# A change to a kernel

A Trainium2 kernel in raw Bass. Each change is traced through the code before it is run; then its result is given, and at the end why.

## The inputs

From the reference program:

~~~python
kernel_name = 'mk_gps_d1_gnn_r8_11a605'
~~~

The reference program's inputs, by name, type and shape:

~~~text
x: float32 [6250, 256]
src: int32 [106250]
dst: int32 [106250]
edge_attr_3: float32 [106250, 3]
L0_gnn_W: float32 [256, 256]
L0_gnn_a_src: float32 [8, 32]
L0_gnn_a_dst: float32 [8, 32]
L0_gnn_edge_W: float32 [256, 3]
L0_gnn_edge_b: float32 [256]
L0_gnn_bias: float32 [256]
L0_mix_W_qkv: float32 [256, 768]
L0_mix_b_qkv: float32 [768]
L0_mix_W_out: float32 [256, 256]
L0_mix_b_out: float32 [256]
L0_ffn_Wr: float32 [256, 8]
L0_ffn_br: float32 [8]
L0_ffn_ln_g: float32 [8, 256]
L0_ffn_ln_b: float32 [8, 256]
L0_ffn_W1: float32 [8, 256, 1024]
L0_ffn_b1: float32 [8, 1024]
L0_ffn_W2: float32 [8, 1024, 256]
L0_ffn_b2: float32 [8, 256]
~~~

## The kernel

This version passes the check below. Parts that the changes do not touch are left out, as marked.

~~~python
from contextlib import ExitStack
import numpy as np
import concourse.bass as bass
from concourse import mybir
F32 = mybir.dt.float32
I32 = mybir.dt.int32
BF16 = mybir.dt.bfloat16
ALU = mybir.AluOpType
ACT = mybir.ActivationFunctionType
AX = mybir.AxisListType
P = 128
N = 6250
C = 256
NT = -(-N // P)
NP = NT * P
LAST = N - (NT - 1) * P
HEADS, HD = 8, 32
E = 106250
EG = -(-E // P)
EP = EG * P
ROW = C + 2 * HEADS
REC = 32
CAP = 36
GS = 4
GMAX = CAP // GS
FRONT = 4
SO = 8
DC = 64
X = 8
FH = 1024
FT = 256
# ... lines 32 to 35 left out
class Chain:
    def __init__(self, eng, sem, per=0):
        self.eng, self.sem, self.per, self.base, self.k = eng, sem, per, 0, 0
    def tile(self, t):
        self.base, self.k = t * self.per, 0
    def end(self):
        assert self.k == self.per, self.k
    def step(self, ins):
        ins.then_inc(self.sem, 1)
        self.k += 1
    def wait(self):
        self.eng.wait_ge(self.sem, self.base + self.k)
    def run(self, ins):
        self.step(ins)
        self.wait()
def after(eng, sem, value):
    if not isinstance(value, int) or value > 0:
        eng.wait_ge(sem, value)
def gate(eng, sem, value, passed):
    after(eng, sem, value)
    eng.sem_inc(passed, 1)
# ... lines 57 to 61 left out
def steps(eng, n, step, ring=2):
# ... lines 63 to 70 left out
def bc(ap, axis, n):
    shape = list(ap.shape)
    shape.insert(axis, n)
    return ap.unsqueeze(axis).to_broadcast(shape)
def at_tile(buf, t):
    return buf[:, bass.ds(t, 1), :].rearrange("p a c -> p (a c)")
# ... lines 77 to 83 stand in the diff
    v.wait_ge(mm, 1)
    ch.run(v.tensor_copy(tot, total[:, 0:c]))
    if pad is not None:
        pad(tot)
    ch.run(v.tensor_tensor_scan(off, ones[:, 0:c], tot, 0.0, ALU.mult, ALU.add))
# ... lines 89 to 102 stand in the diff
    ys = nc.dram_tensor("ys", [FMAX * FT, C], F32).ap()
    with ExitStack() as top:
        def sb(name, shape, dt=F32, ctx=top):
            return ctx.enter_context(nc.sbuf_tensor(name, shape, dt))
        def sem(name, ctx=top):
            return ctx.enter_context(nc.semaphore(name))
        def recycled(names, ctx):
            made = [nc.alloc_semaphore(name=name) for name in names]
            def clear():
                nc.clear_and_free_semaphores(made)
                nc.all_engine_barrier()
            ctx.callback(clear)
            return made
        psum = top.enter_context(nc.psum_tensor("psum", [P, 8 * 512], F32))
        bank = [psum[:, 512 * i:512 * i + 512] for i in range(8)]
        ident = sb("ident", [P, P])
        tri = sb("tri", [P, P])
        ones = sb("ones", [P, P])
        iota = sb("iota", [P, P])
        eps = sb("eps", [P, 1])
# ... lines 123 to 129 stand in the diff
        over = sb("over", [P, 1], I32)
        mask = sb("mask", [P, NT, CAP])
        ew = sb("ew", [P, 4, C], BF16)
# ... lines 133 to 136 left out
        passed = sem("passed")
        with ExitStack() as ph:
# ... lines 139 to 152 left out
            cen = sb("cen", [P, 6], ctx=ph)
            erow = sb("erow", [P, C], ctx=ph)
            esel = sb("esel", [P, 3], ctx=ph)
# ... lines 156 to 191 stand in the diff
                                         (bvc[:], bv_in), (wout[:], wout_in.rearrange(rows, p=P)), (bout[:], bout_in),
                                         (gbias[:], gbias_in), (whs[:, :, 0:C], whT_in.rearrange(rows, p=P)),
# ... lines 194 to 225 stand in the diff
                                          start=(o == 0), stop=(o == 1), skip_group_check=True)
                        for o in range(2):
                            pe.matmul(bank[1][:, 0:C], bvrep[:, o, :], wout[:, o, :], start=(o == 0), stop=(o == 1),
                                      skip_group_check=True)
                        for ic in range(2):
                            for o in range(2):
# ... lines 232 to 272 stand in the diff
                        ch.run(v.tensor_scalar(cen[:], cen[:], -1.0 / C, None, ALU.mult))
                        for o in range(2):
                            for a in range(2):
                                ch.step(v.tensor_scalar(wqk[:, o, a, :], wqk[:, o, a, :], cen[:, 2 * o + a:2 * o + a + 1], None, ALU.add))
                            ch.step(v.tensor_scalar(bqk[:, o, :], bqk[:, o, :], cen[:, 4 + o:5 + o], None, ALU.add))
# ... lines 278 to 283 stand in the diff
                        ch.run(v.tensor_copy(epart[:, 2, :], erest[:]))
                        ch.run(v.tensor_scalar(erest[:], epart[:, 0, :], esel[:, 0:1], None, ALU.mult))
# ... lines 286 to 290 left out
                        v.wait_ge(prep_mm, 1)
                        ch.step(v.tensor_copy(wmo[:].rearrange("p o c -> p (o c)"), bank[0][:]))
                        ch.step(v.tensor_copy(whs[:, :, C:ROW], bank[2][:, 0:32].rearrange("p (o c) -> p o c", o=2)))
# ... lines 294 to 335 stand in the diff
                        gi = info[:, :, 0]
                        ch.run(v.tensor_scalar(slots, dmax[:], float(GS + 1), float(CAP), ALU.max, ALU.min))
                        ch.run(v.tensor_scalar(groups, slots, float(GS - 1), None, ALU.add))
# ... lines 339 to 368 left out
                        slot = bc(iota[:, 0:CAP], 1, NT)
                        past = onehot[:, 0:NT * CAP].rearrange("p (t s) -> p t s", t=NT)
                        ch.step(v.tensor_tensor(mask[:], slot, bc(lead, 2, CAP), ALU.is_lt))
# ... lines 372 to 424 stand in the diff
                tab = sb("tab", [P, 2, ROW], ctx=nd)
                qk = sb("qk", [P, 2, 2, C], ctx=nd)
# ... lines 427 to 437 left out
                c_ln, c_post, c_act, c_end = (sem(s, nd) for s in ("c_ln", "c_post", "c_act", "c_end"))
                ld_x, x_ready, var_ready, sd_ready, xn_ready, xt_mm, xt_ready, q_mm, h_mm, m_mm = (
                    sem(s, nd) for s in ("ld_x", "x_ready", "var_ready", "sd_ready", "xn_ready", "xt_mm",
                                         "xt_ready", "q_mm", "h_mm", "m_mm"))
                qk_ready, k2_ready, q4_ready, k2n_ready, k4_ready, g_mm, q2n_ready, m_added = (
                    sem(s, nd) for s in ("qk_ready", "k2_ready", "q4_ready", "k2n_ready", "k4_ready", "g_mm",
                                         "q2n_ready", "m_added"))
                tab_ready, zero_ready, ss_ready, rs_ready, gt_ready, kv_mm = (
                    sem(s, nd) for s in ("tab_ready", "zero_ready", "ss_ready", "rs_ready", "gt_ready", "kv_mm"))
                st_zero = sem("st_zero", nd)
                st_tab = [sem(f"st_tab{i}", nd) for i in range(2)]
                st_q = [sem(f"st_q{i}", nd) for i in range(2)]
                XT, QP, HP, MP, GP, CP = bank[0], bank[1], bank[2], bank[3], bank[4], bank[5]
                with nc.Block() as block:
                    @block.sync
                    def _(sp):
                        v3 = x[0:(NT - 1) * P, :].rearrange("(t p) c -> p t c", p=P)
                        for a in range(4):
                            sp.dma_start(xm[:, 12 * a:12 * a + 12, :], v3[:, 12 * a:12 * a + 12, :]).then_inc(ld_x, 16)
                        sp.wait_ge(x_ready, 1)
                        sp.dma_start(xm[0:LAST, NT - 1, :], x[(NT - 1) * P:N, :]).then_inc(ld_x, 16)
                        sp.wait_ge(zero_ready, 1)
                        sp.dma_start(xs.rearrange("(r p) c -> p r c", p=P), bc(zero[:, 0:C], 1, (FMAX + 2) * FT // P)).then_inc(st_zero, 16)
                        sp.dma_start(ys.rearrange("(r p) c -> p r c", p=P), bc(zero[:, 0:C], 1, FMAX * FT // P)).then_inc(st_zero, 16)
                        def store(t, b):
                            after(sp, tab_ready, t + 1)
                            sp.dma_start(table[bass.ds(t * P, P), :], tab[:, b, :]).then_inc(st_tab[b], 16)
                            after(sp, q2n_ready, t + 1)
                            sp.dma_start(q2d[bass.ds(t * P, P), :], q2r[:, b, :]).then_inc(st_q[b], 16)
# ... lines 467 to 473 left out
                    def _(pe):
# ... lines 475 to 477 left out
                        def project(t, b):
                            after(pe, xn_ready, t + 1)
                            after(pe, xt_ready, t)
                            for o in range(2):
                                mm = pe.transpose(XT[:, P * o:P * o + P], xn[:, b, P * o:P * o + P], ident[:])
                            mm.then_inc(xt_mm, 1)
                            for ps, w, width, free, done in (
# ... lines 485 to 489 left out
                                for o in range(2):
                                    mm = pe.matmul(ps[:, 0:width], xT[:, b, P * o:P * o + P], w[:, o, :],
                                                   start=(o == 0), stop=(o == 1))
                                mm.then_inc(done, 1)
                        def sums(t, b, n):
                            after(pe, k2n_ready, t + 1)
                            after(pe, k4_ready, t + 1)
                            for o in range(2):
# ... lines 498 to 501 left out
                                mm = pe.matmul(CP[:, 2 + o:3 + o], k4[0:n, b, P * o:P * o + P], ones[0:n, 0:1],
                                               start=False, stop=False, skip_group_check=True)
                            mm.then_inc(g_mm, 1)
                        def step(t, b):
                            if not (isinstance(t, int) and t == NT):
                                project(t, b)
                            if not (isinstance(t, int) and t == 0):
                                sums(t - 1, 1 - b, LAST if isinstance(t, int) and t == NT else P)
                        steps(pe, NT + 1, step)
                        pe.wait_ge(gt_ready, 1)
                        for cb in range(2):
                            for o in range(2):
                                mm = pe.matmul(XT[:, C * cb:C * cb + C], gts[:, o, P * cb:P * cb + P], wmo[:, o, :],
# ... lines 515 to 517 left out
                    def _(act):
                        def first(t, b):
# ... lines 520 to 536 left out
                        def step(t, b):
                            if not (isinstance(t, int) and t == NT):
                                first(t, b)
                            if not (isinstance(t, int) and t == 0):
                                squares(t - 1, 1 - b)
# ... lines 542 to 589 left out
                        def step(t, b):
                            if not (isinstance(t, int) and t == NT):
                                first(t, b)
                            if not (isinstance(t, int) and t == 0):
                                second(t - 1, 1 - b)
# ... lines 595 to 609 left out
        with ExitStack() as ed:
# ... lines 611 to 628 left out
            with ExitStack() as eb:
# ... lines 630 to 639 left out
                RT = [bank[4].bitcast(BF16), bank[5].bitcast(BF16)]
                AC = [bank[6], bank[7]]
# ... lines 642 to 653 left out
                    def _(sp):
                        def store(t, b):
                            after(sp, oo_ready, t + 1)
                            sp.dma_start(aggs[bass.ds(t * P, P), :], oo[:, b, :]).then_inc(st_oo[b], 16)
                        steps(sp, NT, store)
                        sp.wait_ge(st_oo[0], 16 * 25)
                        sp.wait_ge(st_oo[1], 16 * 24)
# ... lines 661 to 874 left out
                    def _(sp):
                        def tile(t, j):
                            sp.dma_start(oo[:, 0, :], aggs[bass.ds(t * P, P), :]).then_inc(ld_row, 16)
                            after(sp, row_done, j + 1)
                            sp.dma_start(aggs[bass.ds(t * P, P), :], oo[:, 1, :]).then_inc(st_row, 16)
                            after(sp, st_row, 16 * j + 16)
                            sp.sem_inc(passed, 1)
                        over_tiles(sp, tile)
# ... lines 883 to 916 left out
                    def _(act):
                        def chunk(q):
                            after(act, turned, q + 1)
                            act.copy(recT[:, 0, 0:SG, :].rearrange("p k e -> p (k e)"), RT[0][:, 0:SG * P]).then_inc(rec_ready, 1)
                            after(act, al_ready, q + 1)
                            act.activation(pr[:, 0, 0:(SO + 1) * HEADS], al[:, 0, 0:(SO + 1) * HEADS], ACT.Exp).then_inc(exp_ready, 1)
                        over_tiles(act, lambda t, j: over_chunks(act, t, chunk))
# ... lines 924 to 992 left out
        with ExitStack() as ro:
# ... lines 994 to 1008 left out
            both = sb("both", [P, X * NT], ctx=ro)
# ... lines 1010 to 1027 left out
            QT, MX, UT, LG = bank[0], bank[1], bank[2], bank[3]
            with nc.Block() as block:
                @block.sync
                def _(sp):
                    sp.dma_start(wr[:], wr_in.rearrange("(o p) c -> p o c", p=P)).then_inc(ld_wr, 16)
                    sp.dma_start(br[:], br_in).then_inc(ld_wr, 16)
                    def load(t, b):
                        after(sp, q_mm, t - 1)
                        sp.dma_start(qrow[:, b, :], q2d[bass.ds(t * P, P), :]).then_inc(ld_q[b], 16)
                    steps(sp, NT, load)
# ... lines 1038 to 1078 left out
                    def step(t, b):
                        if not (isinstance(t, int) and t == NT):
                            mix(t, b)
                        if not (isinstance(t, int) and t == 0):
                            router(t - 1, 1 - b)
# ... lines 1084 to 1089 left out
                def _(act):
                    def first(t, b):
# ... lines 1092 to 1102 left out
                    def step(t, b):
                        if not (isinstance(t, int) and t == NT):
                            first(t, b)
                        if not (isinstance(t, int) and t == 0):
                            second(t - 1, 1 - b)
# ... lines 1108 to 1118 left out
                def _(v):
                    ln = Chain(v, c_ln, 6)
                    def first(t, b):
# ... lines 1122 to 1148 left out
                    def step(t, b):
                        if not (isinstance(t, int) and t == NT):
                            first(t, b)
                        if not (isinstance(t, int) and t == 0):
                            second(t - 1, 1 - b)
# ... lines 1154 to 1157 left out
                    top, tmp = small[:, 1, :], small[:, 2, :]
# ... lines 1159 to 1163 left out
                    v.sem_inc(ex_in, 1)
# ... lines 1165 to 1184 left out
                    v.sem_inc(cnt_ready, 1)
                    def pad(tot):
# ... lines 1187 to 1190 left out
                        ch.run(v.tensor_copy(tot, int_a[:]))
                        ch.run(v.tensor_tensor_scan(small[:, 3, 0:X], ones[:, 0:X], tot, 0.0, ALU.mult, ALU.add))
                        ch.run(v.tensor_copy(xinfo[:, X, 0:1], small[:, 3, X - 1:X]))
# ... lines 1194 to 1200 stand in the diff
                        ch.run(v.tensor_reduce(tmp, over(hot[:]), AX.X, ALU.add))
                        ch.run(v.tensor_copy(xplace[:, :, k], tmp))
                    v.sem_inc(place_ready, 1)
        with ExitStack() as ff:
# ... lines 1205 to 1214 left out
            ld_b, ld_xr, x_mm, xt_ready, h_mm, gelu_done, y_mm, y_out, y_stored, st_y, w_used, y_free, y_rows = (
                sem("f_" + s, ff) for s in ("ld_b", "ld_xr", "x_mm", "xt_ready", "h_mm", "gelu_done", "y_mm", "y_out",
                                            "y_stored", "st_y", "w_used", "y_free", "y_rows"))
            ld_w = [sem(f"f_ld_w{i}", ff) for i in range(2)]
            FM = FH // P
            HB = bank[1:5]
# ... lines 1221 to 1223 left out
            with nc.Block() as block:
                @block.sync
                def _(sp):
                    def rows(i):
                        return xs[bass.ds(i * FT, FT), :].rearrange("(r p) c -> p r c", p=P)
                    sp.sem_inc(y_stored, 1)
                    sp.dma_start(xr[:], rows(0)).then_inc(ld_xr, 16)
                    for dst, src in ((fb1[:], b1_in), (fb2[:].rearrange("p e c -> p (e c)"), b2_in), (lng[:], lng_in),
                                     (lnb[:], lnb_in)):
                        sp.dma_start(dst, src).then_inc(ld_b, 16)
# ... lines 1234 to 1236 left out
                    with sp.Fori(0, n) as i:
# ... lines 1238 to 1240 left out
                        sp.dma_start(ys[bass.ds(i * FT, FT), :].rearrange("(r p) c -> p r c", p=P), yo[:]).then_inc(st_y, 16)
                        after(sp, st_y, (i + 1) * 16)
                        sp.sem_inc(y_stored, 1)
# ... lines 1244 to 1246 left out
                def _(pool):
                    for e in range(X):
                        after(pool, w_used, e - 1)
                        pool.dma_start(fw1[:, e % 2, :, :], w1[e].rearrange("(o p) f -> p o f", p=P)).then_inc(ld_w[e % 2], 16)
                        pool.dma_start(fw2[:, e % 2, :, :], w2[e].rearrange("(m p) c -> p m c", p=P)).then_inc(ld_w[e % 2], 16)
                @block.tensor
                def _(pe):
                    def turn(i):
                        after(pe, ld_xr, (i + 1) * 16)
                        for o in range(2):
                            for r in range(2):
                                mm = pe.transpose(bank[0][:, FT * o + P * r:FT * o + P * r + P], xr[:, r, P * o:P * o + P], ident[:])
                        mm.then_inc(x_mm, 1)
                    turn(0)
                    for e in range(X):
                        n, before = tiles_of(pe, e)
                        pe.wait_ge(ld_w[e % 2], 32 * (e // 2 + 1))
                        with pe.Fori(0, n) as c:
                            i = pe.snap(before + c)
                            after(pe, xt_ready, i + 1)
                            for m in range(FM):
                                after(pe, gelu_done, i * FM + m + 1)
                                for o in range(2):
                                    mm = pe.matmul(HB[m % 4][:, 0:FT], fw1[:, e % 2, o, P * m:P * m + P], xT[:, o, :],
# ... lines 1271 to 1273 left out
                            for r in range(2):
                                if r == 0:
                                    after(pe, y_free, i + 1)
                                for m in range(FM):
                                    if r == 0:
                                        after(pe, gelu_done, i * FM + m + 5)
                                    mm = pe.matmul(bank[5 + r][:, 0:C], hT[:, m, P * r:P * r + P], fw2[:, e % 2, m, :],
# ... lines 1281 to 1284 left out
                def _(act):
                    act.sem_inc(gelu_done, 4)
                    act.wait_ge(ld_b, 64)
                    for e in range(X):
                        n, before = tiles_of(act, e)
                        with act.Fori(0, n) as c:
                            i = act.snap(before + c)
                            for m in range(FM):
                                after(act, h_mm, i * FM + m + 1)
                                act.activation(hT[:, m, :], HB[m % 4][:, 0:FT], ACT.Gelu,
                                               bias=fb1[:, FM * e + m:FM * e + m + 1]).then_inc(gelu_done, 1)
                @block.vector
                def _(v):
# ... lines 1298 to 1335 left out
                def _(pool):
                    def fetch(t, b):
                        after(pool, o_ready, t - R + 1)
                        pool.tensor_copy(cidx[:, b, :], at_tile(xplace, t)).then_inc(c_pool, 1)
                        gate(pool, c_pool, t + 1, passed)
                        for k in range(2):
                            pool.indirect_dma_start(yrow[:, b, k, :], None, ys,
                                                    bass.IndirectOffsetOnAxis(ap=cidx[:, b, k:k + 1], axis=0)).then_inc(ld_y[b], 16)
                    steps(pool, NT, fetch, R)
# ... lines 1345 to 1353 left out
                    def step(t, b):
                        after(v, st_o[b], 4 * (t - b))
                        add(t, b)
                    steps(v, NT, step, R)
                @block.sync
                def _(sp):
                    def store(t, b):
                        after(sp, o_ready, t + 1)
                        if isinstance(t, int) and t == NT - 1:
                            sp.dma_start(out[t * P:N, :], orow[0:LAST, b, :]).then_inc(st_o[b], 16)
                        else:
                            sp.dma_start(out[bass.ds(t * P, P), :], orow[:, b, :]).then_inc(st_o[b], 16)
                    steps(sp, NT, store, R)
                    for b in range(R):
                        sp.wait_ge(st_o[b], 16 * (NT // R + (b < NT % R)))
# ... lines 1369 to 1375 left out
        pad = np.full((EP - E,) + v.shape[1:], fill, v.dtype)
# ... lines 1377 to 1413 left out
~~~

## The check

Each version is built for the chip and then run in the instruction-level simulator with its race detector on. The run must end, and the outputs must be finite and agree with the reference within bounds. A version can fail by a data race, a semaphore race, a deadlock, NaN or inf, wrong values, a read of memory that it has not written, or a refusal by the build. The simulator fills memory that was never written with NaN and refuses most reads of bytes that still belong to an earlier tile.

## Change 1, to the kernel above

~~~diff
--- before.py
+++ after.py
@@ -77,7 +77,7 @@
 def places(v, ch, mm, onehot, scan, small, below, total, ones, classes, pad):
     c = classes
     cnt, tot, off, row = small[:, 0, 0:c], small[:, 4, 0:c], small[:, 5, 0:c], small[:, 6, 0:c]
-    ch.run(v.tensor_tensor_scan(scan[:], ones[:, 0:1].to_broadcast([P, onehot.shape[1]]), onehot[:], 0.0,
+    ch.run(v.tensor_tensor_scan(scan, ones[:, 0:1].to_broadcast([P, onehot.shape[1]]), onehot, 0.0,
                                 ALU.mult, ALU.add))
     ch.run(v.tensor_tensor_scan(row, ones[:, 0:c], cnt, 0.0, ALU.mult, ALU.add))
     ch.run(v.tensor_tensor(row, row, cnt, ALU.subtract))
@@ -89,14 +89,13 @@
     ch.run(v.tensor_tensor(off, off, tot, ALU.subtract))
     ch.run(v.tensor_tensor(off, off, row, ALU.subtract))
     ch.run(v.scalar_tensor_tensor(out=off, in0=below[:, 0:c], scalar=-1.0, in1=off, op0=ALU.add, op1=ALU.add))
-    s3 = scan[:].rearrange("p (c t) -> p c t", c=c)
+    s3 = scan.rearrange("p (c t) -> p c t", c=c)
     ch.run(v.tensor_tensor(s3, s3, bc(off, 2, onehot.shape[1] // c), ALU.add))
 def gps_kernel(nc, x, dst_i, src_i, attr, wqk_in, bqk_in, wvT_in, bv_in, wout_in, bout_in, gbias_in, whT_in,
                wh_in, asd_in, erow_in, wr_in, br_in, lng_in, lnb_in, w1, b1_in, w2, b2_in,
                ident_in, tri_in, sel_in, iota_in, node_in, out):
     table = nc.dram_tensor("table", [NP, ROW], F32).ap()
     recs = nc.dram_tensor("recs", [EP + FRONT, REC], BF16).ap()
-    meta = nc.dram_tensor("meta", [NP, 4], I32).ap()
     q2d = nc.dram_tensor("q2d", [NP, C], F32).ap()
     aggs = nc.dram_tensor("aggs", [NP, C], F32).ap()
     xs = nc.dram_tensor("xs", [(FMAX + 2) * FT, C], F32).ap()
@@ -123,7 +122,7 @@
         xm = sb("xm", [P, NT, C])
         kvo = sb("kvo", [P, 2, C])
         degs = sb("degs", [P, NT])
-        metas = sb("metas", [P, NT, 4], I32)
+        metas = sb("metas", [P, NT, 2], I32)
         place_i = sb("place_i", [P, NT], I32)
         fetch = sb("fetch", [P, NT + 1, 2], I32)
         info = sb("info", [P, NT, 6], I32)
@@ -156,36 +155,62 @@
             epart = sb("epart", [P, 3, C], BF16, ctx=ph)
             erest = sb("erest", [P, C], ctx=ph)
             with ExitStack() as hs:
-                zero_bf = sb("zero_bf", [P, 512], BF16, ctx=hs)
-                iota_bf = sb("iota_bf", [P, P], BF16, ctx=hs)
-                dsti = sb("dsti", [P, EG], I32, ctx=hs)
-                part_i = sb("part_i", [P, EG], I32, ctx=hs)
-                dlo = sb("dlo", [P, EG], ctx=hs)
-                dhi = sb("dhi", [P, EG], ctx=hs)
-                oh_lo = sb("oh_lo", [P, 3, P], BF16, ctx=hs)
-                oh_hi = sb("oh_hi", [P, 3, NT], BF16, ctx=hs)
+                BL = EG // 3
+                RG = EG // 3
+                part = xm[:].rearrange("p t c -> p (t c)")
+                FIT = NT * C // BL
+                rows_a = part.bitcast(I32)[:, 0:FIT * BL].rearrange("p (t s) -> p t s", t=FIT)
+                rows_b = sb("rows_b", [P, NT - FIT, BL], I32, ctx=hs)
+                def node_row(t):
+                    return rows_a[:, t, :] if t < FIT else rows_b[:, t - FIT, :]
+                onehot = part[:, 0:DC * NT]
+                scan = part[:, DC * NT:2 * DC * NT]
+                bndi = sb("bndi", [P, 3], I32, ctx=hs)
+                bndf = sb("bndf", [P, 3], ctx=hs)
+                diag = sb("diag", [P, 3, P], ctx=hs)
+                bnd = sb("bnd", [P, 3 * P], ctx=hs)
+                below = sb("below", [P, 3 * P], ctx=hs)
+                nodes = sb("nodes", [P, NT], I32, ctx=hs)
+                nodef = sb("nodef", [P, NT], ctx=hs)
+                shift = sb("shift", [P, P], ctx=hs)
+                wrap = sb("wrap", [P, P], ctx=hs)
+                wcol = sb("wcol", [P, 2], ctx=hs)
+                blk = sb("blk", [P, NT], ctx=hs)
+                blki = sb("blki", [P, NT], I32, ctx=hs)
+                fine = sb("fine", [P, NT], ctx=hs)
+                first = sb("first", [P, NT + 1], ctx=hs)
                 deg = sb("deg", [P, NT], ctx=hs)
                 small = sb("small", [P, 8, DC], ctx=hs)
-                nodes = sb("nodes", [P, NT], I32, ctx=hs)
-                msrc = sb("msrc", [P, NT, 5], I32, ctx=hs)
-                mstage = sb("mstage", [P, 4, 5], I32, ctx=hs)
+                posi = sb("posi", [P, NT], I32, ctx=hs)
+                poslo = sb("poslo", [P, NT], ctx=hs)
+                poshi = sb("poshi", [P, NT], ctx=hs)
+                hot_hi = sb("hot_hi", [P, NT, NT], ctx=hs)
+                vals = sb("vals", [P, NT, 3, NT], ctx=hs)
                 dmax = sb("dmax", [P, NT], ctx=hs)
-                onehot = sb("onehot", [P, DC * NT], ctx=hs)
-                scan = sb("scan", [P, DC * NT], ctx=hs)
-                (ld_const, ld_w, ld_edge, dve_c, pe_c, act_c, pool_c, prep_ready, prep_mm, oh_lo_ready, oh_hi_ready, oh_used,
-                 hist_done, iota_ready, hi_ready, deg_ready, deg_mm, cnt_ready, cnt_mm, msrc_ready, degs_ready, dmax_ready,
-                 meta_in) = recycled(
-                    ("ld_const", "ld_w", "ld_edge", "t_dve", "t_pe", "t_act", "t_pool", "prep_ready", "prep_mm", "oh_lo_ready",
-                     "oh_hi_ready", "oh_used", "hist_done", "iota_ready", "hi_ready", "deg_ready", "deg_mm", "cnt_ready",
-                     "cnt_mm", "msrc_ready", "degs_ready", "dmax_ready", "meta_in"), hs)
-                st_meta = recycled([f"st_meta{i}" for i in range(4)], hs)
+                att = sb("att", [P, EG, 3], ctx=hs)
+                srci = sb("srci", [P, EG], I32, ctx=hs)
+                rest = sb("rest", [P, RG, 3], ctx=hs)
+                rec = sb("rec", [P, RG, REC], BF16, ctx=hs)
+                hot_lo = part[:, 0:NT * P].rearrange("p (t e) -> p t e", t=NT)
+                recs_v = recs[FRONT:FRONT + EP, :].rearrange("(p g) c -> p g c", p=P)
+                (ld_const, ld_bnd, ld_w, ld_att, dve_c, act_c, bnd_ready, bnd_mm, blk_ready, prep_ready, prep_mm,
+                 rec_split, rec_copied, st_rec, st_front) = recycled(
+                    ("ld_const", "ld_bnd", "ld_w", "ld_att", "t_dve", "t_act", "bnd_ready", "bnd_mm", "blk_ready",
+                     "prep_ready", "prep_mm", "rec_split", "rec_copied", "st_rec", "st_front"), hs)
+                (first_ready, next_mm, cnt_ready, cnt_mm, vals_ready, hot_ready, meta_mm, degs_ready, dmax_ready) = recycled(
+                    ("first_ready", "next_mm", "cnt_ready", "cnt_mm", "vals_ready", "hot_ready", "meta_mm",
+                     "degs_ready", "dmax_ready"), hs)
+                NC = 7
+                ld_rows = recycled([f"ld_rows{i}" for i in range(NC)], hs)
                 with nc.Block() as block:
                     @block.sync
                     def _(sp):
-                        for dst, src in ((ident, ident_in), (tri, tri_in), (iota, iota_in), (esel, sel_in),
-                                         (nodes, node_in)):
+                        sp.dma_start(bndi[:], dst_i.rearrange("p (k s) -> p k s", s=BL)[:, :, 0],
+                                     allow_slow_non_contiguous=True).then_inc(ld_bnd, 16)
+                        for dst, src in ((nodes, node_in), (ident, ident_in), (tri, tri_in), (iota, iota_in), (esel, sel_in)):
                             sp.dma_start(dst[:], src).then_inc(ld_const, 16)
-                        sp.dma_start(dsti[:], dst_i).then_inc(ld_edge, 16)
+                        sp.dma_start(att[:], attr).then_inc(ld_att, 16)
+                        sp.dma_start(srci[:], src_i).then_inc(ld_att, 16)
                         rows = "(o p) c -> p o c"
                         for dst, src in ((wqk[:].rearrange("p o a c -> p o (a c)"), wqk_in.rearrange(rows, p=P)),
                                          (bqk[:].rearrange("p a c -> p (a c)"), bqk_in), (wvT[:], wvT_in.rearrange(rows, p=P)),
@@ -194,32 +219,28 @@
                                          (wh[:], wh_in.rearrange(rows, p=P)), (asd[:], asd_in.rearrange(rows, p=P)),
                                          (erow[:], erow_in)):
                             sp.dma_start(dst, src).then_inc(ld_w, 16)
-                        for j in range(4):
-                            sp.wait_ge(st_meta[j], 16 * (NT // 4 + (j < NT % 4)))
-                        sp.dma_start(metas[:], meta.rearrange("(t p) c -> p t c", p=P)).then_inc(meta_in, 16)
+                        for k in range(3):
+                            sp.wait_ge(rec_copied, k + 1)
+                            if k == 0:
+                                sp.dma_start(recs[0:FRONT, :], rec[0:FRONT, 0, :]).then_inc(st_front, 16)
+                            sp.dma_start(recs_v[:, RG * k:RG * k + RG, :], rec[:]).then_inc(st_rec, 16)
+                        sp.wait_ge(st_rec, 48)
                     @block.gpsimd
                     def _(pool):
-                        pool.wait_ge(msrc_ready, 1)
-                        def place(t, j, n):
-                            if n is not None:
-                                gate(pool, st_meta[j], n, passed)
-                            pool.tensor_copy(mstage[:, j, :], msrc[:, bass.ds(t, 1), :].rearrange("p a c -> p (a c)")).then_inc(pool_c, 1)
-                            gate(pool, pool_c, t + 1, passed)
-                            pool.indirect_dma_start(meta, bass.IndirectOffsetOnAxis(ap=mstage[:, j, 4:5], axis=0),
-                                                    mstage[:, j, 0:4], None).then_inc(st_meta[j], 16)
-                        for j in range(4):
-                            place(j, j, None)
-                        with pool.Fori(1, NT // 4) as i:
-                            for j in range(4):
-                                place(4 * i + j, j, 16 * i)
-                        for j in range(NT % 4):
-                            place(NT - NT % 4 + j, j, 16 * (NT // 4))
+                        blocks = dst_i.rearrange("p (k s) -> (p k) s", s=BL)
+                        for t in range(NT):
+                            if t % NC == 0:
+                                pool.wait_ge(blk_ready, t // NC + 1)
+                            pool.indirect_dma_start(node_row(t), None, blocks,
+                                                    bass.IndirectOffsetOnAxis(ap=blki[:, t:t + 1], axis=0)).then_inc(ld_rows[t // NC], 16)
                         pool.wait_ge(degs_ready, 1)
                         pool.partition_all_reduce(dmax[:], degs[:], P, bass.bass_isa.ReduceOp.max).then_inc(dmax_ready, 1)
                     @block.tensor
                     def _(pe):
+                        pe.wait_ge(bnd_ready, 1)
+                        pe.matmul(bank[3][:, 0:3 * P], ones[:], diag[:].rearrange("p k e -> p (k e)"), start=True,
+                                  stop=True).then_inc(bnd_mm, 1)
                         pe.wait_ge(prep_ready, 1)
-                        pe.wait_ge(ld_w, 16 * 11)
                         for ic in range(2):
                             for o in range(2):
                                 pe.matmul(bank[0][:, C * ic:C * ic + C], wvT[:, o, P * ic:P * ic + P], wout[:, o, :],
@@ -232,41 +253,59 @@
                                 mm = pe.matmul(bank[2][:, 16 * ic:16 * ic + 16], wh[:, o, P * ic:P * ic + P], asd[:, o, :],
                                                start=(o == 0), stop=(o == 1), skip_group_check=True)
                         mm.then_inc(prep_mm, 1)
-                        pe.matmul(bank[3][:, 0:NT], zero_bf[:, 0:P], zero_bf[:, 0:NT], start=True, stop=False,
-                                  skip_group_check=True)
-                        with pe.Fori(0, EG // 3) as i:
-                            for j in range(3):
-                                g = 3 * i + j
-                                pe.wait_ge(oh_hi_ready, g + 1)
-                                pe.wait_ge(oh_lo_ready, g + 1)
-                                pe.matmul(bank[3][:, 0:NT], oh_lo[:, j, :], oh_hi[:, j, :], start=False, stop=False,
-                                          skip_group_check=True).then_inc(oh_used, 1)
-                        pe.matmul(bank[3][:, 0:NT], zero_bf[:, 0:P], zero_bf[:, 0:NT], start=False, stop=True,
-                                  skip_group_check=True).then_inc(hist_done, 1)
-                        pe.wait_ge(deg_ready, 1)
-                        pe.matmul(bank[4][:, 0:NT], tri[:], deg[:], start=True, stop=True)
-                        pe.matmul(bank[5][:, 0:NT], ones[:], deg[:], start=True, stop=True).then_inc(deg_mm, 1)
+                        pe.wait_ge(first_ready, 1)
+                        pe.matmul(bank[4][:, 0:NT], shift[:], first[:, 0:NT], start=True, stop=False)
+                        pe.matmul(bank[4][:, 0:NT], wrap[:], first[:, 1:NT + 1], start=False, stop=True).then_inc(next_mm, 1)
                         pe.wait_ge(cnt_ready, 1)
                         pe.matmul(bank[6][:, 0:DC], tri[:], small[:, 0, :], start=True, stop=True)
                         pe.matmul(bank[7][:, 0:DC], ones[:], small[:, 0, :], start=True, stop=True).then_inc(cnt_mm, 1)
+                        pe.wait_ge(vals_ready, 1)
+                        for t in range(NT):
+                            if t % NC == 0:
+                                pe.wait_ge(hot_ready, t // NC + 1)
+                            mm = pe.matmul(bank[5][:, 0:3 * NT], hot_lo[:, t, :], vals[:, t, :, :].rearrange("p a e -> p (a e)"),
+                                           start=(t == 0), stop=(t == NT - 1))
+                        mm.then_inc(meta_mm, 1)
+                    @block.scalar
+                    def _(act):
+                        ch = Chain(act, act_c)
+                        for k in range(3):
+                            act.wait_ge(rec_split, 2 * k + 1)
+                            for j in (1, 2):
+                                ch.run(act.copy(rec[:, :, 9 * j:9 * j + 9], rec[:, :, 0:9]))
+                            act.wait_ge(rec_split, 2 * k + 2)
+                            act.sem_inc(rec_copied, 1)
                     @block.vector
                     def _(v):
                         ch = Chain(v, dve_c)
-                        v.sem_inc(oh_used, 3)
                         ch.step(v.memset(ones[:], 1.0))
                         ch.step(v.memset(eps[:], LN_EPS))
-                        ch.step(v.memset(zero_bf[:], 0.0))
-                        ch.run(v.memset(ew[:], 0.0))
+                        ch.run(v.memset(first[:], float(E)))
                         v.wait_ge(ld_const, 16 * 5)
+                        v.wait_ge(ld_bnd, 16)
+                        ch.step(v.tensor_copy(nodef[:], nodes[:]))
+                        ch.run(v.tensor_copy(bndf[:], bndi[:]))
+                        for k in range(3):
+                            ch.step(v.tensor_scalar(diag[:, k, :], ident[:], bndf[:, k:k + 1], None, ALU.mult))
                         ch.step(v.tensor_copy(ident_bf[:], ident[:]))
-                        ch.run(v.tensor_copy(iota_bf[:], iota[:]))
-                        v.sem_inc(iota_ready, 1)
-                        v.wait_ge(ld_edge, 16)
-                        ch.run(v.tensor_scalar(part_i[:], dsti[:], 7, None, ALU.logical_shift_right))
-                        ch.run(v.tensor_copy(dhi[:], part_i[:]))
-                        v.sem_inc(hi_ready, 1)
-                        ch.run(v.tensor_scalar(part_i[:], dsti[:], 127, None, ALU.bitwise_and))
-                        ch.run(v.tensor_copy(dlo[:], part_i[:]))
+                        ch.step(v.tensor_scalar(wcol[:, 0:1], nodef[:, 0:1], -1.0, None, ALU.add))
+                        ch.run(v.tensor_scalar(wcol[:, 1:2], nodef[:, 0:1], 0.0, float(P + 4), ALU.is_equal, ALU.mult))
+                        v.sem_inc(bnd_ready, 1)
+                        ch.step(v.tensor_scalar(shift[:], iota[:], wcol[:, 0:1], None, ALU.is_equal))
+                        ch.run(v.tensor_scalar(wcol[:, 1:2], wcol[:, 1:2], -5.0, None, ALU.add))
+                        ch.step(v.tensor_scalar(wrap[:], iota[:], wcol[:, 1:2], None, ALU.is_equal))
+                        v.wait_ge(bnd_mm, 1)
+                        ch.run(v.tensor_copy(bnd[:], bank[3][:, 0:3 * P]))
+                        for c in range(NT // NC):
+                            ts = slice(NC * c, NC * c + NC)
+                            for t in range(NC * c, NC * c + NC):
+                                ch.step(v.tensor_scalar(below[:], bnd[:], nodef[:, t:t + 1], None, ALU.is_lt, ALU.add,
+                                                        accum_out=blk[:, t:t + 1]))
+                            ch.wait()
+                            ch.run(v.tensor_scalar(blk[:, ts], blk[:, ts], -1.0, 0.0, ALU.add, ALU.max))
+                            ch.run(v.tensor_copy(blki[:, ts], blk[:, ts]))
+                            v.sem_inc(blk_ready, 1)
+                        ch.step(v.memset(ew[:], 0.0))
                         v.wait_ge(ld_w, 16 * 11)
                         ch.step(v.tensor_reduce(cen[:, 0:4], wqk[:].rearrange("p o a c -> p (o a) c"), AX.X, ALU.add))
                         ch.run(v.tensor_reduce(cen[:, 4:6], bqk[:], AX.X, ALU.add))
@@ -278,6 +317,22 @@
                             ch.step(v.tensor_scalar(bvrep[:, o, :], ones[:], bvc[:, o:o + 1], None, ALU.mult))
                         ch.run(v.tensor_copy(epart[:, 0, :], erow[:]))
                         v.sem_inc(prep_ready, 1)
+                        def records(k):
+                            g = slice(RG * k, RG * k + RG)
+                            if k:
+                                v.wait_ge(st_rec, 16 * k)
+                                v.wait_ge(st_front, 16)
+                            ch.run(v.tensor_copy(rec[:, :, 0:3], att[:, g, :]))
+                            ch.run(v.tensor_tensor(rest[:], att[:, g, :], rec[:, :, 0:3], ALU.subtract))
+                            ch.run(v.tensor_copy(rec[:, :, 3:6], rest[:]))
+                            ch.run(v.tensor_tensor(rest[:], rest[:], rec[:, :, 3:6], ALU.subtract))
+                            ch.run(v.tensor_copy(rec[:, :, 6:9], rest[:]))
+                            v.sem_inc(rec_split, 1)
+                            ch.step(v.memset(rec[:, :, 27:30], 1.0))
+                            ch.run(v.tensor_copy(rec[:].bitcast(I32)[:, :, REC // 2 - 1], srci[:, g]))
+                            v.sem_inc(rec_split, 1)
+                        v.wait_ge(ld_att, 32)
+                        records(0)
                         ch.run(v.tensor_tensor(erest[:], erow[:], epart[:, 0, :], ALU.subtract))
                         ch.run(v.tensor_copy(epart[:, 1, :], erest[:]))
                         ch.run(v.tensor_tensor(erest[:], erest[:], epart[:, 1, :], ALU.subtract))
@@ -294,42 +349,48 @@
                         ch.run(v.tensor_copy(bvo[:], bank[1][:, 0:C]))
                         ch.run(v.tensor_tensor(bmo[:], bvo[:], bout[:], ALU.add))
                         ch.run(v.tensor_tensor(bmo[:], bmo[:], gbias[:], ALU.add))
-                        k0 = ch.k
-                        with v.Fori(0, EG // 3) as i:
-                            for j in range(3):
-                                g = 3 * i + j
-                                v.wait_ge(oh_used, g + 1)
-                                v.tensor_scalar(oh_hi[:, j, :], iota_bf[:, 0:NT], dhi[:, bass.ds(g, 1)], None,
-                                                ALU.is_equal).then_inc(oh_hi_ready, 1)
-                                v.tensor_scalar(oh_lo[:, j, :], iota_bf[:], dlo[:, bass.ds(g, 1)], None,
-                                                ALU.is_equal).then_inc(oh_lo_ready, 1)
-                        v.wait_ge(hist_done, 1)
-                        ch.run(v.tensor_copy(deg[:], bank[3][:, 0:NT]))
-                        v.sem_inc(deg_ready, 1)
-                        cls, ptr, tmp = small[:, 1, 0:NT], small[:, 2, 0:NT], small[:, 3, 0:NT]
+                        records(1)
+                        records(2)
+                        for t in range(NT):
+                            if t % NC == 0:
+                                v.wait_ge(ld_rows[t // NC], 16 * NC)
+                            ch.step(v.tensor_scalar(rest[:].rearrange("p g c -> p (g c)")[:, 0:BL], node_row(t), nodef[:, t:t + 1],
+                                                    None, ALU.is_lt, ALU.add, accum_out=fine[:, t:t + 1]))
+                        ch.wait()
+                        ch.run(v.scalar_tensor_tensor(out=first[:, 0:NT], in0=blk[:], scalar=float(BL), in1=fine[:],
+                                                      op0=ALU.mult, op1=ALU.add))
+                        v.sem_inc(first_ready, 1)
+                        v.wait_ge(next_mm, 1)
+                        ch.run(v.tensor_tensor(deg[:], bank[4][:, 0:NT], first[:, 0:NT], ALU.subtract))
+                        cls = small[:, 1, 0:NT]
                         ch.run(v.tensor_scalar(cls, deg[:], float(DC - 1), None, ALU.min))
-                        oh3 = onehot[:].rearrange("p (c t) -> p c t", c=DC)
+                        oh3 = onehot.rearrange("p (c t) -> p c t", c=DC)
                         ch.run(v.tensor_tensor(oh3, bc(iota[:, 0:DC], 2, NT), bc(cls, 1, DC), ALU.is_equal))
                         ch.run(v.tensor_reduce(small[:, 0, :], oh3, AX.X, ALU.add))
                         v.sem_inc(cnt_ready, 1)
-                        v.wait_ge(deg_mm, 1)
-                        ch.run(v.tensor_tensor_scan(tmp, ones[:, 0:NT], bank[5][:, 0:NT], 0.0, ALU.mult, ALU.add))
-                        ch.run(v.tensor_tensor(tmp, tmp, bank[5][:, 0:NT], ALU.subtract))
-                        ch.run(v.tensor_tensor(ptr, tmp, bank[4][:, 0:NT], ALU.add))
                         pos = small[:, 7, 0:NT]
                         places(v, ch, cnt_mm, onehot, scan, small, bank[6], bank[7], ones, DC, None)
-                        ch.run(v.tensor_tensor(scan[:], scan[:], onehot[:], ALU.mult))
-                        ch.run(v.tensor_reduce(pos, scan[:].rearrange("p (c t) -> p t c", c=DC), AX.X, ALU.add))
-                        ch.step(v.tensor_copy(msrc[:, :, 0], nodes[:]))
-                        ch.step(v.tensor_copy(msrc[:, :, 1], ptr))
-                        ch.step(v.tensor_copy(msrc[:, :, 2], deg[:]))
-                        ch.step(v.memset(msrc[:, :, 3], 0))
-                        ch.step(v.tensor_copy(msrc[:, :, 4], pos))
+                        ch.run(v.tensor_tensor(scan, scan, onehot, ALU.mult))
+                        ch.run(v.tensor_reduce(pos, scan.rearrange("p (c t) -> p t c", c=DC), AX.X, ALU.add))
                         ch.run(v.tensor_copy(place_i[:], pos))
-                        v.sem_inc(msrc_ready, 1)
-                        v.wait_ge(meta_in, 16)
-                        ch.run(v.tensor_copy(degs[:], metas[:, :, 2]))
+                        ch.step(v.tensor_scalar(posi[:], place_i[:], 127, None, ALU.bitwise_and))
+                        ch.run(v.tensor_scalar(blki[:], place_i[:], 7, None, ALU.logical_shift_right))
+                        ch.step(v.tensor_copy(poslo[:], posi[:]))
+                        ch.run(v.tensor_copy(poshi[:], blki[:]))
+                        ch.run(v.tensor_tensor(hot_hi[:], bc(iota[:, 0:NT], 1, NT), bc(poshi[:], 2, NT), ALU.is_equal))
+                        for j, what in enumerate((nodef[:], first[:, 0:NT], deg[:])):
+                            ch.step(v.tensor_tensor(vals[:, :, j, :], hot_hi[:], bc(what, 2, NT), ALU.mult))
+                        ch.wait()
+                        v.sem_inc(vals_ready, 1)
+                        for c in range(NT // NC):
+                            ts = slice(NC * c, NC * c + NC)
+                            ch.run(v.tensor_tensor(hot_lo[:, ts, :], bc(iota[:], 1, NC), bc(poslo[:, ts], 2, P), ALU.is_equal))
+                            v.sem_inc(hot_ready, 1)
+                        v.wait_ge(meta_mm, 1)
+                        ch.run(v.tensor_copy(degs[:], bank[5][:, 2 * NT:3 * NT]))
                         v.sem_inc(degs_ready, 1)
+                        ch.run(v.tensor_copy(metas[:].rearrange("p t c -> p c t"),
+                                             bank[5][:, 0:2 * NT].rearrange("p (c t) -> p c t", c=2)))
                         v.wait_ge(dmax_ready, 1)
                         slots, groups, lead, run = (small[:, i, 0:NT] for i in (0, 1, 2, 3))
                         upto = small[:, 4, 0:NT]
@@ -372,53 +433,6 @@
                         ch.run(v.tensor_tensor(past, slot, bc(upto, 2, CAP), ALU.is_ge))
                         ch.run(v.tensor_tensor(mask[:], mask[:], past, ALU.max))
                         ch.run(v.tensor_scalar(mask[:], mask[:], MASK, None, ALU.mult))
-            with ExitStack() as rc:
-                RG = EG // 3
-                att = sb("att", [P, EG, 3], ctx=rc)
-                srci = sb("srci", [P, EG], I32, ctx=rc)
-                rest = sb("rest", [P, RG, 3], ctx=rc)
-                rec = sb("rec", [P, RG, REC], BF16, ctx=rc)
-                ld_att, rec_split, rec_copied, st_rec, st_front, r_dve, r_act = (
-                    sem(s, rc) for s in ("ld_att", "rec_split", "rec_copied", "st_rec", "st_front", "r_dve", "r_act"))
-                recs_v = recs[FRONT:FRONT + EP, :].rearrange("(p g) c -> p g c", p=P)
-                with nc.Block() as block:
-                    @block.sync
-                    def _(sp):
-                        sp.dma_start(att[:], attr).then_inc(ld_att, 16)
-                        sp.dma_start(srci[:], src_i).then_inc(ld_att, 16)
-                        for k in range(3):
-                            sp.wait_ge(rec_copied, k + 1)
-                            if k == 0:
-                                sp.dma_start(recs[0:FRONT, :], rec[0:FRONT, 0, :]).then_inc(st_front, 16)
-                            sp.dma_start(recs_v[:, RG * k:RG * k + RG, :], rec[:]).then_inc(st_rec, 16)
-                        sp.wait_ge(st_rec, 48)
-                    @block.vector
-                    def _(v):
-                        ch = Chain(v, r_dve)
-                        v.wait_ge(ld_att, 32)
-                        for k in range(3):
-                            g = slice(RG * k, RG * k + RG)
-                            if k:
-                                v.wait_ge(st_rec, 16 * k)
-                                v.wait_ge(st_front, 16)
-                            ch.run(v.tensor_copy(rec[:, :, 0:3], att[:, g, :]))
-                            ch.run(v.tensor_tensor(rest[:], att[:, g, :], rec[:, :, 0:3], ALU.subtract))
-                            ch.run(v.tensor_copy(rec[:, :, 3:6], rest[:]))
-                            ch.run(v.tensor_tensor(rest[:], rest[:], rec[:, :, 3:6], ALU.subtract))
-                            ch.run(v.tensor_copy(rec[:, :, 6:9], rest[:]))
-                            v.sem_inc(rec_split, 1)
-                            ch.step(v.memset(rec[:, :, 27:30], 1.0))
-                            ch.run(v.tensor_copy(rec[:].bitcast(I32)[:, :, REC // 2 - 1], srci[:, g]))
-                            v.sem_inc(rec_split, 1)
-                    @block.scalar
-                    def _(act):
-                        ch = Chain(act, r_act)
-                        for k in range(3):
-                            act.wait_ge(rec_split, 2 * k + 1)
-                            for j in (1, 2):
-                                ch.run(act.copy(rec[:, :, 9 * j:9 * j + 9], rec[:, :, 0:9]))
-                            act.wait_ge(rec_split, 2 * k + 2)
-                            act.sem_inc(rec_copied, 1)
             with ExitStack() as nd:
                 xn = sb("xn", [P, 2, C], ctx=nd)
                 xT = sb("xT", [P, 2, C], ctx=nd)
@@ -1194,7 +1208,7 @@
                         ch.run(v.tensor_tensor(small[:, 3, 0:X], small[:, 3, 0:X], tot, ALU.subtract))
                         ch.run(v.tensor_copy(xinfo[:, 0:X, 1], small[:, 3, 0:X]))
                         ch.run(v.tensor_scalar(tot, tot, float(FT), None, ALU.mult))
-                    places(v, ch, cnt_mm, both, scan, small, bank[4], bank[5], ones, X, pad)
+                    places(v, ch, cnt_mm, both[:], scan[:], small, bank[4], bank[5], ones, X, pad)
                     s3 = scan[:].rearrange("p (c t) -> p c t", c=X)
                     for k, hot in enumerate((hot1, hot2)):
                         ch.run(v.tensor_tensor(hot[:], hot[:], s3, ALU.mult))
~~~

### Trace

1. Hunks in order.
- `places`: takes APs (`scan`, `onehot`) instead of tensors; both call sites adapted.
- DRAM `meta` removed; `metas` becomes [P, NT, 2].
- `hs` allocations: the histogram buffers go; `rows_a`, `onehot`, `scan`, `hot_lo` alias `xm`; new `rows_b`, `bnd`, `below`, `blk`, `blki`, `fine`, `first`, `hot_hi`, `vals`; `att`, `srci`, `rest`, `rec` move in; new semaphores, `ld_rows[0..6]`.
- Sync: strided load of `bndi`, loads of `att` and `srci`, the record stores.
- GpSimd: 49 indirect gathers into `node_row(t)`.
- PE: `bank[3]` broadcast, `bank[4]` shift, `bank[5]` permutation; `pe.wait_ge(ld_w, 16 * 11)` removed.
- New scalar block; vector block gains the search, `records(k)` and the permutation.
- The separate `rc` block is deleted.

2. Sizes. NT = 49, EG = 831, BL = RG = 277, FIT = 12544 // 277 = 45, so `rows_a` covers elements 0..12464 of `part` and `rows_b` is [P, 4, 277]. NC = 7 gives 7 chunks, matching 7 `ld_rows`. `onehot` is 0..3135, `scan` 3136..6271, `hot_lo` 0..6271; all lie inside 12544. PSUM widths are 384, 49 and 147, each within a bank. The matmul operands `ones`, `diag`, `shift`, `first`, `hot_lo`, `vals` are all F32 in SBUF.

3. Space per partition. Added: `vals` 28812, `hot_hi` 9604, `rec` 17728, `att` 9972, `srci` 3324, `rest` 3324, `rows_b` 4432, three 1536-byte buffers, about 82 KB with the rest. Removed: `onehot` and `scan` 25088, four 3324-byte buffers, about 42 KB with the rest. With `xm` 50176 and `mask` 7056 the printed part is near 150 KB. The weight buffers are left out, so the total cannot be formed.

4. Removed PE wait on `ld_w`. The vector engine runs `v.wait_ge(ld_w, 16 * 11)` before `v.sem_inc(prep_ready, 1)`, and PE waits on `prep_ready`. The order carries through.

5. First vector group. `ch.run(v.tensor_copy(bndf[:], bndi[:]))` waits for every step so far, so `nodef` and `bndf` are complete before `diag` and `wcol` read them. The `ch.run` on `wcol[:, 1:2]` precedes `bnd_ready`, covering `diag` and `ones`. `wrap` is a step, and later `ch.run` calls cover it before `first_ready`. Taking `nodef[p, 0] = p`: `shift[k, m]` is 1 for m = k − 1; `wcol[:, 1]` is 132 − 5 = 127 on partition 0 and −5 elsewhere, so `wrap` sends partition 0 of column t+1 to output 127. Column 49 holds E from the memset. The indices agree.

6. The block search. The loop is
`ch.step(v.tensor_scalar(below[:], bnd[:], nodef[:, t:t + 1], None, ALU.is_lt, ALU.add, accum_out=blk[:, t:t + 1]))`
with `ch.wait()` only after the seven steps of a chunk. `step` does `then_inc` and no wait. Before the loop `ch.k` is 14, waited for by the `bnd` copy. Trip t = 0 writes all of `below` and raises `dve_c` to 15; trip t = 1 writes the same 1536 bytes per partition with no wait for 15; so on to t = 6, then a wait for 21. Chunk 3 (t = 21..27) and chunk 6 (t = 42..48) repeat this. Does anything order two consecutive writes of `below`? No semaphore does; only the queue of the vector engine stands between them. The Trainium skill, "VectorE: DVE Perf Modes", states that the drain between ops is no visibility fence and measures stale data for read-after-write; it describes an accumulator-output op as two instructions. For write-after-write on one engine the Trainium skill does not say. In the printed old code, consecutive `ch.step` calls write disjoint bytes, and every reuse of `erest` goes through `ch.run`. The pairs on `below` are the first printed same-byte writes without a wait. Nobody reads `below`, so values are untouched, but the pair has no ordering edge, on every schedule.

7. Gathers. GpSimd waits `blk_ready` at c+1; `v.sem_inc(blk_ready, 1)` follows the `ch.run` that writes `blki[:, ts]`. Indices are clamped to 0..383, matching 384 rows of `blocks`. Each `ld_rows[c]` gets 7 × 16 = 112 and the wait is `16 * NC`, the full count. `blki` is rewritten only after all seven waits. `xm` is loaded in a later block. This part closes.

8. Records. `rec_split` runs 1, 2 for k = 0; 3, 4 need `st_rec` at 16, which needs `rec_copied` 1, which needs 2. No cycle: sync issues every load before its first `rec_copied` wait. One `st_rec` DMA is in flight at a time, so 16, 32 and 48 are unambiguous. The scalar engine writes columns 9..26, the vector engine 27..31 meanwhile; disjoint. Column 30 and 31 hold the I32 word, so all 32 columns are written. `st_front` is waited for in `records(1)`. `st_rec` 48 is waited for by sync.

9. The fine count. 49 consecutive `ch.step` calls write `rest[...][:, 0:BL]`, with only `ld_rows` waits between them and one `ch.wait()` at the end. The last reader of `rest`, the copy to `rec[:, :, 6:9]`, was a `ch.run`. The same question as step 6 arises 48 more times, and no printed line answers it. The input is I32 against an F32 pointer scalar; values stay below 2^24.

10. Aliases in `xm`. `onehot` is written after the `ch.wait()` that ends the reads of `node_row`. `hot_lo` overwrites `onehot` and `scan` after the `ch.run` reduce into `pos`. PE reads chunk c after `hot_ready` c+1 while the vector engine writes chunk c+1, different bytes. `past` reuses `onehot` after `meta_mm`, attached to the last matmul; the Trainium skill, "TensorE: Matmul & The Clock Gate", states that matmuls finish in program order. That orders the reuse.

11. PSUM. `bank[3]` is read after `bnd_mm`, and PE does not write it again in this block. `bank[4]` is read after `next_mm`; `bank[6]` and `bank[7]` after `cnt_mm`; `bank[5]` after `meta_mm`. Each group opens with `start=True` and has its bank alone. `degs` is complete before `degs_ready`.

12. Values. The search counts edges with destination below the node, which presumes sorted `dst_i`; the old prefix-sum pointer presumes it too, and the padding fill is left out. `first` = 277·blk + fine. `metas` keeps node and pointer; whether left-out lines read a third column cannot be seen.

13. Weighing. Cross-engine waits, aliases, banks and indices close. What stays open is the repeated write of `below` at t = 0, 1, met early and on every schedule, then the same pattern on `rest`. The doubt is whether the detector counts a same-engine write-after-write as ordered by the queue; if so, nothing printed stops a pass. Space and operand refusals are possible but unsupported by printed lines. The forecast is a data race on `below`.

Verdict before the run: it fails with a data race (chance of passing: 42 in 100).

### Result

The version failed with a data race.

~~~text
RaceCondition: Single-core race (core 0)
WRITE(below) without proper synchronization with prior op WRITE(below) which is DVE instruction #16, but this WRITE is only synchronized with DVE instructions through #15.
Prior Instruction I-364 : DVE TensorScalarPtr wait:S[t_dve]>=15 out=[dt.float32@below_set:[[384, 128], [1, 384]], dt.float32@blk_set:[[49, 128], [1, 1]]] in=[dt.float32@bnd_set:[[384, 128], [1, 384]], dt.float32@nodef_set:[[49, 128], [1, 1]]] op0=AluOpType.is_lt reverse0=False op1=AluOpType.add reverse1=False apply_transpose=False is_tensor_scalar_addr=False is_scalar_tensor_tensor=False is_tensor_tensor_scan=False negate_second_output=False  update:S[t_dve]++1
Current Instruction I-365 : DVE TensorScalarPtr out=[dt.float32@below_set:[[384, 128], [1, 384]], dt.float32@blk_set+1:[[49, 128], [1, 1]]] in=[dt.float32@bnd_set:[[384, 128], [1, 384]], dt.float32@nodef_set+1:[[49, 128], [1, 1]]] op0=AluOpType.is_lt reverse0=False op1=AluOpType.add reverse1=False apply_transpose=False is_tensor_scalar_addr=False is_scalar_tensor_tensor=False is_tensor_tensor_scan=False negate_second_output=False  update:S[t_dve]++1
~~~

## Trying a fix

Steps 6 and 9 found it. Prior I-364 is trip t = 0, DVE #16; I-365, t = 1, is synchronized through #15. `ch.k` before the loop is 15, not step 6's 14. Each trip needs its own wait, as do the `fine` loop's writes of `rest`.

~~~diff
--- before.py
+++ after.py
@@ -300,5 +300,5 @@
                             ts = slice(NC * c, NC * c + NC)
                             for t in range(NC * c, NC * c + NC):
-                                ch.step(v.tensor_scalar(below[:], bnd[:], nodef[:, t:t + 1], None, ALU.is_lt, ALU.add,
+                                ch.run(v.tensor_scalar(below[:], bnd[:], nodef[:, t:t + 1], None, ALU.is_lt, ALU.add,
                                                         accum_out=blk[:, t:t + 1]))
                             ch.wait()
@@ -355,5 +355,5 @@
                             if t % NC == 0:
                                 v.wait_ge(ld_rows[t // NC], 16 * NC)
-                            ch.step(v.tensor_scalar(rest[:].rearrange("p g c -> p (g c)")[:, 0:BL], node_row(t), nodef[:, t:t + 1],
+                            ch.run(v.tensor_scalar(rest[:].rearrange("p g c -> p (g c)")[:, 0:BL], node_row(t), nodef[:, t:t + 1],
                                                     None, ALU.is_lt, ALU.add, accum_out=fine[:, t:t + 1]))
                         ch.wait()
~~~

With `ch.run`, each trip waits for its own increment before the next trip writes `below` or `rest`, so both repeated writes gain an edge. Every instruction still raises `dve_c` once, so no count changes, and no space is added; the later `ch.wait()` calls merely repeat a met condition. Gathers and records do not depend on a missing wait. The remaining risk is a later fault hidden by this one, likely in left-out lines; a pass is more probable. Chance of passing: 80 in 100.

The patched version passed the check.

The run confirms that with the added waits the reported race on `below` is gone and that no other fault shows in the check; the patched version was not run on a chip. The patch cures the fault: each write now waits for the previous write of the same bytes. No run tested the `rest` hunk alone, so its need is not proven by a message.

## Why change 1 failed

The message gives the deciding rule: a second write of the same bytes on the vector engine needs a wait or an explicit drain that orders it after the first, and queue order does not count. The replaced histogram loop kept to it: `oh_hi` and `oh_lo` had three slots, rewritten only behind `v.wait_ge(oh_used, g + 1)`. No printed line reads what the two loops write to `below` and `rest`, so by the printed code the added waits change no value and only the checker objects.

The trace in hindsight. Step 6 decided it, with the right pair. Its other counts are one low too: "raises `dve_c` to 15" and "no wait for 15" are 16, "a wait for 21" is 22. The message settles the doubt of step 13: the detector does not take the vector queue as ordering two writes. The pattern of step 9 on `rest` is gone from the patched version. Its pass settles the doubts on space, operand refusal and values for the check. Step 3 could not total the left-out weight buffers; step 5 rested on the assumption `nodef[p, 0] = p`, step 12 on sorted `dst_i` and left-out readers of `metas`.

To carry over. Where a raw Bass kernel writes the same bytes twice on the vector engine, as a loop does with the throwaway main output beside `accum_out`, check that a wait or an explicit drain orders the second write after the first, either directly or through another engine as `oh_used` did. The race detector asks for that order even on one vector queue and even if nothing reads the buffer.
